# Start-up rework: first image loaded ahead of constants and weights, weight staging moved to other arena buffers, weight split delayed, start-up waits redistributed over the engines

A Trainium2 kernel in raw Bass, reviewed for correctness before it was run.

## The reference

~~~python
import numpy as np
import jax
import jax.numpy as jnp
def _softmax(x, axis=-1):
    return jax.nn.softmax(x, axis=axis)
def _gelu(x):
    return jax.nn.gelu(x, approximate=True)
def _silu(x):
    return jax.nn.silu(x)
def _sigmoid(x):
    return jax.nn.sigmoid(x)
def _layernorm(x, axis=-1, eps=1e-5):
    m = jnp.mean(x, axis=axis, keepdims=True)
    v = jnp.var(x, axis=axis, keepdims=True)
    return (x - m) / jnp.sqrt(v + eps)
def _scatter_add(tgt, idx, src, axis=0):
    return tgt.at[idx].add(src)
def _segment_sum(src, seg, n):
    return jax.ops.segment_sum(src, seg, n)
kernel_name = 'mk_conv_preact_d2_conv_nchw512_33f758'
def setup_inputs(seed: int = 0):
    np.random.seed(seed)
    _w = jnp.asarray
    def _rec_inputs():
        import jax
        import jax.numpy as jnp
        _gk = jax.random.key(seed)
        x = -0.000125 + 0.9999 * jax.random.normal(jax.random.fold_in(_gk, 1), (16, 512, 64, 64), jnp.float32)
        return x
    x = _rec_inputs()
    def _L0_conv_setup():
        import jax, jax.numpy as jnp
        import numpy as np
        KERNEL_SIZE = 5
        EPS = 1e-06
        def spatial_descriptor(x, k):
            b, c, h, w = x.shape
            p = k // 2
            xp = jnp.pad(x, ((0, 0), (0, 0), (p, p), (p, p)))
            corrs = [jnp.sum(x * jax.lax.dynamic_slice(xp, (0, 0, di, dj), (b, c, h, w)), axis=1) for di in range(k) for dj in range(k)]
            return jnp.stack(corrs, axis=1)
        key = jax.random.key(seed)
        k1, k2 = jax.random.split(key)
        b, c, h, w = (16, 512, 64, 64)
        hidden = 512
        input_dim = c + KERNEL_SIZE * KERNEL_SIZE
        x = jax.random.normal(k1, (b, c, h, w), dtype=jnp.float32)
        W = jax.random.normal(k2, (hidden, input_dim), dtype=jnp.float32) * (1.0 / np.sqrt(input_dim))
        bias = jnp.zeros((hidden,), dtype=jnp.float32)
        return {'x': x, 'W': W, 'bias': bias}
    _L0_conv_all = _L0_conv_setup()
    _L0_conv_in = {k: v for k, v in _L0_conv_all.items() if k in ('W', 'bias', )}
    del _L0_conv_all
    def _L1_conv_setup():
        import jax, jax.numpy as jnp
        import numpy as np
        KERNELS = (1, 3, 5, 7, 9, 11, 13)
        def _maxpool_same(x, k):
            if k == 1:
                return x
            return jax.lax.reduce_window(x, -jnp.inf, jax.lax.max, window_dimensions=(1, 1, k, k), window_strides=(1, 1, 1, 1), padding='SAME')
        key = jax.random.key(seed)
        k_x, k_w1, k_b1, k_w2, k_b2 = jax.random.split(key, 5)
        b, c, h, w = (8, 512, 64, 64)
        c16 = c // 16
        x = jax.random.normal(k_x, (b, c, h, w), dtype=jnp.float32)
        w1 = jax.random.normal(k_w1, (c16, c), dtype=jnp.float32) * (1.0 / np.sqrt(c))
        b1 = jax.random.normal(k_b1, (c16,), dtype=jnp.float32) * 0.1
        w2 = jax.random.normal(k_w2, (c, c16), dtype=jnp.float32) * (1.0 / np.sqrt(c16))
        b2 = jax.random.uniform(k_b2, (c,), dtype=jnp.float32, minval=0.0, maxval=6.0)
        return {'x': x, 'w1': w1, 'b1': b1, 'w2': w2, 'b2': b2}
    _L1_conv_all = _L1_conv_setup()
    _L1_conv_in = {k: v for k, v in _L1_conv_all.items() if k in ('w1', 'b1', 'w2', 'b2', )}
    del _L1_conv_all
    return {
        "x": x,
        "L0_conv_W": _L0_conv_in["W"],
        "L0_conv_bias": _L0_conv_in["bias"],
        "L1_conv_w1": _L1_conv_in["w1"],
        "L1_conv_b1": _L1_conv_in["b1"],
        "L1_conv_w2": _L1_conv_in["w2"],
        "L1_conv_b2": _L1_conv_in["b2"],
    }
def reference(x, L0_conv_W, L0_conv_bias, L1_conv_w1, L1_conv_b1, L1_conv_w2, L1_conv_b2):
    import jax
    import jax.numpy as jnp
    def _L0_conv_ref(x, W, bias):
        import jax, jax.numpy as jnp
        import numpy as np
        KERNEL_SIZE = 5
        EPS = 1e-06
        def spatial_descriptor(x, k):
            b, c, h, w = x.shape
            p = k // 2
            xp = jnp.pad(x, ((0, 0), (0, 0), (p, p), (p, p)))
            corrs = [jnp.sum(x * jax.lax.dynamic_slice(xp, (0, 0, di, dj), (b, c, h, w)), axis=1) for di in range(k) for dj in range(k)]
            return jnp.stack(corrs, axis=1)
        k = KERNEL_SIZE
        gs = spatial_descriptor(x, k)
        norm = jnp.sqrt(jnp.sum(gs * gs, axis=1, keepdims=True) + EPS)
        gs = gs / norm
        feat = jnp.concatenate([x, gs], axis=1)
        out = jnp.einsum('bchw,oc->bohw', feat, W) + bias[None, :, None, None]
        return jax.nn.relu(out)
    def _L1_conv_ref(x, w1, b1, w2, b2):
        import jax, jax.numpy as jnp
        import numpy as np
        KERNELS = (1, 3, 5, 7, 9, 11, 13)
        def _maxpool_same(x, k):
            if k == 1:
                return x
            return jax.lax.reduce_window(x, -jnp.inf, jax.lax.max, window_dimensions=(1, 1, k, k), window_strides=(1, 1, 1, 1), padding='SAME')
        b, c, h, w = x.shape
        n_k = len(KERNELS)
        gap = jnp.mean(x, axis=(2, 3))
        hmid = jax.nn.relu(jnp.einsum('bc,ec->be', gap, w1) + b1)
        score = jnp.einsum('be,ce->bc', hmid, w2) + b2
        s = jax.nn.relu(score)
        q_s = jnp.clip(jnp.floor(jax.lax.stop_gradient(s)), 0, n_k - 2).astype(jnp.int32)
        q_b = q_s + 1
        pools = jnp.stack([_maxpool_same(x, k) for k in KERNELS], axis=2)
        s_out = jnp.take_along_axis(pools, q_s[:, :, None, None, None], axis=2)[:, :, 0]
        b_out = jnp.take_along_axis(pools, q_b[:, :, None, None, None], axis=2)[:, :, 0]
        frac_b = (s - q_s.astype(s.dtype))[:, :, None, None]
        frac_s = (q_b.astype(s.dtype) - s)[:, :, None, None]
        return frac_b * b_out + frac_s * s_out + x
    def _gn(v, G=32, eps=1e-5):
        B_, C_, H_, W_ = v.shape
        g = v.reshape(B_, G, C_ // G, H_, W_)
        m = jnp.mean(g, axis=(2, 3, 4), keepdims=True)
        s = jnp.var(g, axis=(2, 3, 4), keepdims=True)
        return ((g - m) / jnp.sqrt(s + eps)).reshape(v.shape)
    def _ln_c(v, eps=1e-6):
        m = jnp.mean(v, axis=1, keepdims=True)
        s = jnp.var(v, axis=1, keepdims=True)
        return (v - m) / jnp.sqrt(s + eps)
    def _ln_t(v, eps=1e-5):
        m = jnp.mean(v, axis=-1, keepdims=True)
        s = jnp.var(v, axis=-1, keepdims=True)
        return (v - m) / jnp.sqrt(s + eps)
    def _to_tokens(v):
        B_, C_, H_, W_ = v.shape
        return v.reshape(B_, C_, H_ * W_).transpose(0, 2, 1)
    def _from_tokens(t, like):
        B_, C_, H_, W_ = like.shape
        return t.transpose(0, 2, 1).reshape(B_, C_, H_, W_)
    x = x + _L0_conv_ref(_gn(x), L0_conv_W, L0_conv_bias)
    x = x + _L1_conv_ref(_gn(x), L1_conv_w1, L1_conv_b1, L1_conv_w2, L1_conv_b2)
    return x
_drawn_inputs = setup_inputs
def setup_inputs(seed=0):
    import zlib
    import numpy as np
    out = dict(_drawn_inputs(seed))
    spreads = {'L0_conv_bias': (0.0, 0.1)}
    factors = {'L1_conv_w1': 7.04, 'L1_conv_b1': 3.854}
    for name, (base, spread) in spreads.items():
        noise = np.random.default_rng([zlib.crc32(name.encode()), seed]).standard_normal(out[name].shape)
        drawn = base * np.exp(spread * noise) if base else spread * noise
        out[name] = jnp.asarray(drawn.astype(out[name].dtype))
    for name, factor in factors.items():
        out[name] = (out[name] * factor).astype(out[name].dtype)
    return out
~~~

## The kernel before

This version passed the check below.

Parts that the change does not touch are left out, as marked.

~~~python
import numpy as np
from contextlib import ExitStack
import concourse.bass as bass
from concourse import mybir
P = 128
C, H, W = 512, 64, 64
PIX = H * W
CT = C // P
ROWS = 8
CH = H // ROWS
CW = ROWS * W
NB = H // 2
PAIRS = ROWS // 2
PRING = 2 * PAIRS
AFTER, SAME, BEFORE = range(3)
KS = 5
D = KS * KS
CG = 16
HID = 32
NCLS = 6
SC = 64.0
EPS = 1e-5
EPS_D = 1e-6
RING = 4
LOWEST = -3.4028234663852886e38
PADY = 2
PADR = 6
REC = 4
MAGIC = 1.5 * 2.0 ** 23
BUFS = 4
TURN = 12
REP = 3 * 32
QUADS = 4
QW = CW // QUADS
def const_arrays():
    p = np.arange(P)
    band = (np.abs(p[:, None] % W - p[None, :] % W) <= KS // 2).astype(np.float32)
    pick = np.zeros((P, 3, 2, QUADS, 32), np.float32)
    for role in range(3):
# ... lines 40 to 50 left out
    ones = np.ones((P, P), np.float32)
    return np.concatenate([band, pick.reshape(P, -1), ssum, gavg, ident, before, ones], axis=1)
CONST_W = P + 3 * 2 * QUADS * 32 + P + 4 * P
def turned_rows():
# ... lines 55 to 61 left out
def build(nc, x, wt, wturn, bias, w1t, b1, w2t, b2, consts, out):
    fp32, fp16, i32 = mybir.dt.float32, mybir.dt.float16, mybir.dt.int32
    ALU, ACT, AX = mybir.AluOpType, mybir.ActivationFunctionType, mybir.AxisListType
    B = x.shape[0]
    NC = B * CT
    NPL = NC * P
    NT = -(-(NC + NCLS - 1) // BUFS) * BUFS
    COLS = min(8, NC // 2)
    assert NT % TURN == 0 and B >= 4 and (B - 2) % 7 == 0 and NC % (2 * COLS) == 0
    nc.disable_value_cache = True
    x_v = x.rearrange("b (t p) h w -> b p t (h w)", p=P)
    wturn_v = wturn.rearrange("a (b n) -> (a b) n", n=C)[0:64, :].rearrange("(m q) n -> m (q n)", q=2)
    out_rows = out.rearrange("b c h w -> (b c) (h w)")
    y_dram = nc.dram_tensor("y_planes", [NPL, PIX], fp32, kind="Internal").ap()
    y_v = y_dram.rearrange("(b t p) n -> b p t n", t=CT, p=P)
    wide_dram = nc.dram_tensor("wide_planes", [NPL, PIX], fp32, kind="Internal").ap()
    wide_v = wide_dram.rearrange("(b t p) n -> b p t n", t=CT, p=P)
    no_out = nc.dram_tensor("no_out", [NT, REC], fp32, kind="Internal").ap()
    rec_dram = nc.dram_tensor("plane_records", [NPL, REC], fp32, kind="Internal").ap()
    ctx = ExitStack()
    with ctx:
        def sem(name):
            return ctx.enter_context(nc.semaphore(name))
        def sb(name, shape, dt):
            return ctx.enter_context(nc.sbuf_tensor(name, shape, dt))
        cst = sb("cst", [P, CONST_W], fp32)
        o = 0
        band = cst[:, o:o + P]; o += P
        pick = cst[:, o:o + 6 * QUADS * 32].rearrange("p (r e t m) -> p r e t m", r=3, e=2, t=QUADS)
        o += 6 * QUADS * 32
        ssum = cst[:, o:o + P]; o += P
        gavg = cst[:, o:o + P]; o += P
        ident = cst[:, o:o + P]; o += P
        before = cst[:, o:o + P]; o += P
        ones = cst[:, o:o + P]; o += P
        bias_sb = sb("bias_sb", [P, CT], fp32)
        epsd = sb("epsd", [P, 1], fp32)
        epsg = sb("epsg", [P, 1], fp32)
        bnx = sb("bnx", [P, CT, CH, 6], fp32)
        bny = sb("bny", [P, CT, CH, 6], fp32)
        aggx = sb("aggx", [P, CT, 2], fp32)
        aggy = sb("aggy", [P, CT, 2], fp32)
        ymv = sb("ymv", [P, B * CT * 2], fp32)
        gm = sb("gm", [P, CT], fp32)
        gd = sb("gd", [P, CT], fp32)
        grs = sb("grs", [P, CT], fp32)
        gbias = sb("gbias", [P, CT], fp32)
        grstd = sb("grstd", [P, CT], fp32)
        ARENA = 50944
        arena = sb("arena", [P, ARENA], fp32)
        pos = [0]
        def take(n):
            pos[0] += n
            assert pos[0] <= ARENA
            return arena[:, pos[0] - n:pos[0]]
        take(2 * CT * PIX)
        gh = take(CT * RING * CW // 2).bitcast(fp16).rearrange("p (t n) -> p t n", t=CT)
        gl = take(CT * RING * CW // 2).bitcast(fp16).rearrange("p (t n) -> p t n", t=CT)
        g32 = take(2 * CW).rearrange("p (s n) -> p s n", s=2)
        bq_off = pos[0]
        bq_at = [0, PAIRS * P, 2 * PAIRS * P]
        bq_all = take(2 * PAIRS * P + PRING * P)
        bq = [bq_all[:, 0:PAIRS * P], bq_all[:, PAIRS * P:2 * PAIRS * P], bq_all[:, 2 * PAIRS * P:]]
        sq = take(QW)
        fn = take(QW)
        fh = take(QW).bitcast(fp16).rearrange("p (s n) -> p s n", s=2)
        fl = take(QW).bitcast(fp16).rearrange("p (s n) -> p s n", s=2)
        tpair = take(CW).bitcast(fp16).rearrange("p (s n) -> p s n", s=2)
        pairs_f = take(CT * ROWS * (W // 2 + 1))
        pairs_m = pairs_f.rearrange("p (t h w) -> p t h w", t=CT, h=ROWS)
        relu = pairs_f[:, 0:2 * CW].rearrange("p (s n) -> p s n", s=2)
        wide_f = take(CT * CW)
        wide = wide_f.rearrange("p (t h w) -> p t h w", t=CT, h=ROWS)
        wh = take(CT * C // 2).bitcast(fp16).rearrange("p (t n) -> p t n", t=CT)
        wl = take(CT * C // 2).bitcast(fp16).rearrange("p (t n) -> p t n", t=CT)
        wd = take(2 * C // 2).bitcast(fp16)
        stage_w = arena[:, CT * PIX:CT * PIX + CT * C].rearrange("p (t n) -> p t n", t=CT)
        stage_d = arena[:, CT * PIX + CT * C:CT * PIX + (CT + 2) * C]
        def xs_quarter(par, q):
            return arena[:, bass.ds(par * (CT * PIX), CT * PIX)]\
                .rearrange("p (t n) -> p t n", t=CT)[:, :, q * (PIX // 4):(q + 1) * (PIX // 4)]
        v = lambda n: take(n)
        pos[0] = (B - 2) % 2 * CT * PIX
        w1_sb = v(CT * HID).rearrange("p (t e) -> p t e", t=CT)
        w2_sb = v(C)
        b1_sb = v(1)
        b2_sb = v(CT)
        pos[0] = 2 * CT * PIX
        sm, sd, sa, sr, scc, sgap = (v(NC) for _ in range(6))
        score, cls, fs, fb, tmp = (v(NC) for _ in range(5))
        hid = v(B)
        onehot = v(NCLS * NC)
        incl = v(NCLS * NC)
        rank = v(NCLS * NC)
        zeros = v(NC)
        tiles, tincl, tbase, tb128 = (v(NCLS) for _ in range(4))
        slot, slot_hi, slot_lo = (v(NC) for _ in range(3))
        plane_i = v(NC).bitcast(i32)
        plane_f = v(NC)
        lane_i = v(P).bitcast(i32)
        lane = v(P)
        at_lane = v(2 * COLS * P).rearrange("p (s j n) -> p s j n", s=2, j=COLS)
        at_tile = v(2 * COLS * NT).rearrange("p (s j n) -> p s j n", s=2, j=COLS)
        empty = v(NT)
        tnum_i = v(NT).bitcast(i32)
        tnum = v(NT)
        sel, unsel = (v(NT) for _ in range(2))
        not_first = v(1)
        tcls = v(NT)
        recs = v(NC * REC).rearrange("p (n e) -> p n e", e=REC)
        assert pos[0] <= 2 * CT * PIX + CT * RING * CW
        pos[0] = 0
        bufs = v(BUFS * PIX).rearrange("p (b n) -> p b n", b=BUFS)
        source = v(2 * (H + 2 * PADY) * W).rearrange("p (s h w) -> p s h w", s=2, w=W)
        hbuf_f = v((H + 2 * PADR) * W)
        hbuf = hbuf_f.rearrange("p (h w) -> p h w", w=W)
        small_f = v(2 * H * (W + 2))
        small = small_f.rearrange("p (s h w) -> p s h w", s=2, h=H)
        big = v(2 * PIX).rearrange("p (s n) -> p s n", s=2)
        half_m = v(36 * W)
        ids = v(NT)
        ids_i = v(NT).bitcast(i32)
        recs_in = v(BUFS * REC).rearrange("p (b e) -> p b e", e=REC)
        diag = v(2 * 2 * P).rearrange("p (s k n) -> p s k n", s=2, k=2)
        cls_i = v(NT).bitcast(i32)
        src_ids = v(NT).bitcast(i32)
        psum = ctx.enter_context(nc.psum_tensor("psum", [P, 8, 512], fp32))
        GRAM0, BANK_A, BANK_N = 4, 6, 7
        s_const = sem("s_const")
        s_wd_in = sem("s_wd_in")
        s_wsplit = sem("s_wsplit")
        x_loaded = [sem(f"x_loaded{q}") for q in range(4)]
        y_stored = [sem(f"y_stored{q}") for q in range(4)]
        s_xagg = sem("s_xagg")
        s_gavg = sem("s_gavg")
        s_gsq = sem("s_gsq")
        s_vchain = sem("s_vchain")
        s_carry_a = sem("s_carry_a")
        s_gh = sem("s_gh")
        s_gl = sem("s_gl")
        s_chunk_used = sem("s_chunk_used")
        s_gram = sem("s_gram")
        s_masked = sem("s_masked")
        s_turned = sem("s_turned")
        s_after = sem("s_after")
        s_pick = sem("s_pick")
        s_sq = sem("s_sq")
        s_norm = sem("s_norm")
        s_root = sem("s_root")
        s_rinv = sem("s_rinv")
        s_fn = sem("s_fn")
        s_th = sem("s_th")
        s_t = sem("s_t")
        grouped = [sem(f"grouped{h}") for h in range(2)]
        s_conv = sem("s_conv")
        s_relu = sem("s_relu")
        s_added = sem("s_added")
        s_y = sem("s_y")
        s_pairs = sem("s_pairs")
        s_middle = sem("s_middle")
        s_wide = sem("s_wide")
        s_order = sem("s_order")
        wide_stored = sem("wide_stored")
        s_ymv = sem("s_ymv")
        s_yagg = sem("s_yagg")
        s_newton = sem("s_newton")
        s_issue = sem("s_issue")
        s_carry = sem("s_carry")
# ... lines 230 to 235 left out
        s_sorted = sem("s_sorted")
        s_recs = sem("s_recs")
        s_rec = sem("s_rec")
        s_recs_clear = sem("s_recs_clear")
        s_onehot = sem("s_onehot")
        s_at = sem("s_at")
        s_placed = sem("s_placed")
        s_pads = sem("s_pads")
        gathered = [sem(f"gathered{b}") for b in range(BUFS)]
        sourced = [sem(f"sourced{b}") for b in range(2)]
        written = [sem(f"written{b}") for b in range(BUFS)]
        s_rows = sem("s_rows")
        s_own = sem("s_own")
        s_pool = sem("s_pool")
        s_diag = sem("s_diag")
        s_mix = sem("s_mix")
        s_first = sem("s_first")
        s_opened = sem("s_opened")
        s_res = sem("s_res")
        block = ctx.enter_context(nc.Block())
        GROUPED = 3 * QUADS * 16
        STATS_CHAIN = 7
        STATS_AT = 4
        def xs(ct, lo, n, par):
            return arena[:, bass.ds(par * (CT * PIX) + (ct * PIX + lo), n)]
        def classed(a):
            return a.rearrange("p (k s) -> p s k", k=8)
        def by_column(a):
            return a.rearrange("p (s k) -> p s k", k=8)
        def gram_parts(t):
            parts, row = [], 2 * t
            while row < min(2 * t + 4, H):
                end = min(2 * t + 4, H, (row // (RING * ROWS) + 1) * RING * ROWS)
                parts.append(((row - 2 * t) * W, (row % (RING * ROWS)) * W, (end - row) * W))
                row = end
            return parts
        @block.sync
        def _(sp):
            sp.dma_start(cst[:, :], consts[:, :]).then_inc(s_const, 16)
            sp.dma_start(bias_sb[:, :], bias.rearrange("(t p) -> p t", p=P),
                         allow_slow_non_contiguous=True).then_inc(s_const, 16)
            for q in range(4):
                sp.dma_start(xs_quarter(0, q), x_v[0, :, :, q * 1024:(q + 1) * 1024]).then_inc(x_loaded[q], 16)
                if q == 0:
                    sp.dma_start(stage_w, wt[0:C, :].rearrange("(t p) n -> p t n", p=P)).then_inc(s_const, 16)
                if q == 1:
                    for rep in range(3):
                        sp.dma_start(stage_d[32 * rep:32 * rep + 32, :], wturn_v).then_inc(s_wd_in, 16)
            sp.wait_ge(s_wsplit, 6)
            sp.wait_ge(s_vchain, 1)
            for q in range(4):
                sp.dma_start(xs_quarter(1, q), x_v[1, :, :, q * 1024:(q + 1) * 1024]).then_inc(x_loaded[q], 16)
            def regroup(i, c):
                n, half = i * CH + c, c % 2
                sp.wait_ge(s_th, n + 1)
                if not (isinstance(i, int) and i == 0 and c < 2):
                    sp.wait_ge(s_conv, (n - 1) * CT)
                for rep, src in ((0, fh), (1, fh), (2, fl)):
                    if rep == 2:
                        sp.wait_ge(s_t, n + 1)
                    for t in range(QUADS):
                        sp.dma_start(tpair[32 * rep:32 * rep + 32, half, t * QW:(t + 1) * QW],
                                     src[32 * t:32 * t + 32, half, :]).then_inc(grouped[half], 16)
            def store(i, q):
                sp.wait_ge(s_y, i * (CH * CT) + (q + 1) * 2 * CT)
                sp.dma_start(y_v[bass.ds(i, 1), :, :, q * 1024:(q + 1) * 1024].rearrange("b p t n -> p (b t) n"),
                             xs_quarter(i % 2, q)).then_inc(y_stored[q], 16)
            def store_wide(i, c):
                sp.wait_ge(s_wide, i * CH + c + 1)
                sp.dma_start(wide_v[bass.ds(i, 1), :, :, c * CW:(c + 1) * CW].rearrange("b p t n -> p (b t) n"),
                             wide_f.rearrange("p (t n) -> p t n", t=CT)).then_inc(wide_stored, 16)
            def load(i, q):
                sp.wait_ge(s_wide, i * CH + 2 * q + 2)
                sp.sem_inc(s_order, 1)
                sp.wait_ge(y_stored[q], (i + 1) * 16)
                sp.dma_start(xs_quarter(i % 2, q),
                             x_v[bass.ds(i + 2, 1), :, :, q * 1024:(q + 1) * 1024].rearrange("b p t n -> p (b t) n"))\
                  .then_inc(x_loaded[q], 16)
            def image(i, prev=True, load_prev=True, load_own=True):
                for c in range(CH):
                    if c >= 2:
                        store_wide(i, c - 2)
                    elif prev:
                        store_wide(i - 1, CH + c - 2)
                    regroup(i, c)
                    if c == 0 and prev:
                        store(i - 1, 3)
                    if c % 2 == 0 and c:
                        store(i, c // 2 - 1)
                    if c < 2 and load_prev:
# ... lines 326 to 459 left out
        def _(act):
            def group_root(k):
                act.wait_ge(s_gavg, 2 * k + 2)
                act.activation(grs[:, :], psum[:, BANK_N, CT:2 * CT], ACT.Sqrt, bias=epsg[:, :]).then_inc(s_gsq, 1)
            def normalise(i, c, cts=range(CT), first=False):
                n0 = (i * CH + c) * CT
# ... lines 466 to 482 left out
                    act.wait_ge(s_middle, chunk)
                if isinstance(n, int) and n < 2:
                    pass
                else:
                    act.wait_ge(s_added, n - 1)
                act.activation(relu[:, o % 2, :], psum[:, o, :], ACT.Relu, bias=bias_sb[:, o:o + 1],
                               scale=1.0 / (SC * SC)).then_inc(s_relu, 1)
            def after(i, c):
                act.wait_ge(s_turned, i * CH + c + 1)
                n = (PAIRS - 1) * P if c == CH - 1 else PAIRS * P
                act.activation(bq[AFTER][:, 0:n], psum[:, BANK_N, 0:n], ACT.Copy).then_inc(s_after, 1)
            def image(i, last):
                for c in range(CH):
                    n = i * CH + c
                    first = isinstance(n, int) and n == 0
                    ahead = (i, c + 3) if c + 3 < CH else None if last else (i + 1, c + 3 - CH)
                    soon = ahead and c + 3 != CH
                    if soon:
                        normalise(*ahead, cts=(0, 1), first=first)
                    act.wait_ge(s_pick, n + 1)
                    act.activation(sq, psum[:, BANK_A, 0:QW], ACT.Square).then_inc(s_sq, 1)
                    if soon:
                        normalise(*ahead, cts=(2,))
                    act.wait_ge(s_norm, n + 1)
                    act.activation(sq, psum[:, BANK_N, 0:QW], ACT.Sqrt, bias=epsd[:, :]).then_inc(s_root, 1)
                    if not first:
                        for o in range(CT):
                            conv_out(n - 1, o)
                    if ahead and not soon:
                        normalise(*ahead, cts=(0, 1))
                    if c + 1 < CH:
                        after(i, c + 1)
                    elif not last:
                        after(i + 1, 0)
                    if ahead:
                        normalise(*ahead, cts=(3,) if soon else (2, 3))
                    if c == STATS_AT and not last:
                        group_root(i + 1)
            act.wait_ge(s_wsplit, 1)
            group_root(0)
            for c in range(3):
                normalise(0, c, first=True)
            after(0, 0)
            image(0, False)
            if B > 2:
                with act.Fori(1, B - 1) as i:
                    image(i, False)
            image(B - 1, True)
            for o in range(CT):
                conv_out(B * CH - 1, o)
            act.wait_ge(s_smm, 2)
            act.activation(sr, psum[:, 1, 0:NC], ACT.Sqrt, bias=epsg[:, :]).then_inc(s_sroot, 1)
            def diagonals(t, u):
                s = u % 2
                act.wait_ge(gathered[u], turns_done(t, u))
                if not (isinstance(t, int) and t < 2):
                    act.wait_ge(s_res, (t - 1) * 8)
                for k in range(2):
                    ins = act.activation(diag[:, s, k, :], ident, ACT.Copy, scale=recs_in[:, u, k + 1:k + 2])
                ins.then_inc(s_diag, 1)
            def first_terms(t, u):
                if not (isinstance(t, int) and t == 0):
                    act.wait_ge(s_res, t * 8)
                with act.If(class_of(t) < NCLS):
                    for b in range(8):
                        act.activation(psum[:, b, :], bufs[:, u, b * CW:(b + 1) * CW], ACT.Identity,
                                       bias=recs_in[:, u, 3:4], scale=recs_in[:, u, 0:1]).then_inc(s_first, 1)
                with act.Else():
                    act.sem_inc(s_first, 8)
                act.wait_ge(s_first, (t + 1) * 8)
                act.wait_ge(s_diag, t + 1)
                act.activation(recs_in[:, u, :], ident[:, 0:REC], ACT.Copy, scale=0.0)
            def results(t, u):
                act.wait_ge(s_diag, t + 1)
                with act.If(class_of(t) < NCLS):
                    for b in range(8):
                        act.wait_ge(s_mix, t * 8 + b + 1)
                        act.activation(bufs[:, u, b * CW:(b + 1) * CW], psum[:, b, :], ACT.Copy).then_inc(s_res, 1)
                with act.Else():
                    act.wait_ge(s_mix, t * 8 + 8)
                    if not (isinstance(t, int) and t == 0):
                        act.wait_ge(s_res, t * 8)
                    act.sem_inc(s_res, 8)
            def class_of(t):
                return act.value_load(cls_i[0:1, bass.ds(t, 1)], min_val=0, max_val=NCLS)
            def turns_done(t, u):
                return (t // BUFS + 1) * 32 if isinstance(t, int) else turns[0](t, u)
            turns = [None]
            def step(t, u):
                if not (isinstance(t, int) and t == 0):
                    results(t - 1, (u - 1) % BUFS)
                first_terms(t, u)
                if not (isinstance(t, int) and t + 1 >= NT):
                    diagonals(t + 1, (u + 1) % BUFS)
            act.wait_ge(s_sorted, 1)
            diagonals(0, 0)
            act.wait_ge(s_opened, 1)
            for u in range(TURN):
                step(u, u % BUFS)
            with act.Fori(1, NT // TURN - 1) as g:
                for u in range(TURN):
                    turns[0] = lambda t, b: (g * (TURN // BUFS) + ((u + 1) // BUFS + 1)) * 32
                    step(g * TURN + u, u % BUFS)
            for u in range(TURN):
                step(NT - TURN + u, u % BUFS)
            results(NT - 1, BUFS - 1)
        @block.vector
        def _(dve):
            def split_conv_weights():
                dve.wait_ge(s_const, 48)
                dve.tensor_scalar(stage_w, stage_w, SC, None, ALU.mult).then_inc(s_wsplit, 1)
                dve.wait_ge(s_wsplit, 1)
                dve.tensor_copy(wh, stage_w).then_inc(s_wsplit, 1)
                dve.wait_ge(s_wsplit, 2)
                dve.tensor_tensor(wl, stage_w, wh, ALU.subtract).then_inc(s_wsplit, 1)
            def split_descriptor_weights():
                dve.wait_ge(s_wd_in, 48)
                dve.tensor_scalar(stage_d[0:REP, :], stage_d[0:REP, :], SC, None, ALU.mult).then_inc(s_wsplit, 1)
                dve.wait_ge(s_wsplit, 4)
                dve.tensor_copy(wd[0:REP, :], stage_d[0:REP, :]).then_inc(s_wsplit, 1)
                dve.wait_ge(s_wsplit, 5)
                dve.tensor_tensor(wd[32:64, :], stage_d[32:64, :], wd[32:64, :], ALU.subtract).then_inc(s_wsplit, 1)
            def x_stats(i, c):
                dve.wait_ge(x_loaded[c // 2], (i + 1) * 16)
                for ct in range(CT):
                    last = dve.bn_stats(bnx[:, ct, c, :], xs(ct, c * CW, CW, i % 2))
                if c == CH - 1:
                    last.then_inc(s_vchain, 1)
            def group_sums(i):
                b = i * STATS_CHAIN
                dve.wait_ge(s_vchain, b + 1)
                dve.sem_inc(s_carry, 1)
                for ct in range(CT):
                    last = dve.bn_aggr(aggx[:, ct, :], bnx[:, ct, :, :].rearrange("p c s -> p (c s)"))
                last.then_inc(s_xagg, 1)
            def group_spreads(i):
                b = i * STATS_CHAIN
                dve.wait_ge(s_xagg, 2 * i + 1)
                dve.wait_ge(s_gavg, 2 * i + 1)
                dve.tensor_copy(gm[:, :], psum[:, BANK_N, 0:CT]).then_inc(s_vchain, 1)
                dve.wait_ge(s_vchain, b + 2)
                dve.tensor_tensor(gd[:, :], aggx[:, :, 0], gm[:, :], ALU.subtract).then_inc(s_vchain, 1)
                dve.wait_ge(s_vchain, b + 3)
                dve.tensor_tensor(gd[:, :], gd[:, :], gd[:, :], ALU.mult).then_inc(s_vchain, 1)
                dve.wait_ge(s_vchain, b + 4)
                dve.tensor_tensor(gd[:, :], gd[:, :], aggx[:, :, 1], ALU.add).then_inc(s_xagg, 1)
            def group_values(i):
                b = i * STATS_CHAIN
# ... lines 631 to 644 left out
            def mask(i, t):
# ... lines 646 to 648 left out
                if t + 1 < NB:
                    dst = arena[:, bq_off + same:bq_off + 2 * before_ - same]\
                        .rearrange("p (r n) -> p r n", r=2)[:, :, 0:P]
                    dve.tensor_tensor(dst.rearrange("p r (k s) -> p r s k", k=8),
                                      psum[:, bank, 0:2 * P].rearrange("p (r s k) -> p r s k", r=2, k=8),
                                      band.rearrange("p (s k) -> p s k", k=8).unsqueeze(1).to_broadcast([P, 2, 16, 8]),
                                      ALU.mult).then_inc(s_masked, 1)
                    return
                dve.tensor_tensor(classed(bq_all[:, same:same + P]), by_column(psum[:, bank, 0:P]),
                                  by_column(band), ALU.mult).then_inc(s_masked, 1)
            def y_stats(i, c, o):
                n = (i * CH + c) * CT + o
# ... lines 661 to 663 left out
            def wide_rows(i, c):
                n = i * CH + c
                y = arena[:, bass.ds(i % 2 * (CT * PIX), CT * PIX)]\
                    .rearrange("p (t h w) -> p t h w", t=CT, w=W)[:, :, c * ROWS:(c + 1) * ROWS, :]
                half = W // 2
# ... lines 669 to 860 left out
            OWN = 20
# ... lines 862 to 925 left out
                    if k != 2:
                        window(rows, rows_mid, small_rows, k)
                    op(inner, sm_[:, :, 0:W], sm_[:, :, 2:W + 2])
                    op(bg, hbuf[:, PADR - 1:PADR - 1 + H, :], hbuf[:, PADR + 1:PADR + 1 + H, :], signal=s_pool)
                assert used[0] <= OWN
                dve.sem_inc(s_own, OWN - used[0])
            def tile(t, u, loaded=32, wide_loaded=None):
                cls_t = dve.value_load(cls_i[0:1, bass.ds(t, 1)], min_val=0, max_val=NCLS)
                def waits():
                    if not (isinstance(t, int) and t < 2):
                        dve.wait_ge(s_mix, (t - 1) * 8)
                    if not (isinstance(t, int) and t == 0):
                        dve.wait_ge(s_pool, t)
                def branch(lo, hi):
                    if lo == hi:
                        waits()
                        if lo == NCLS:
                            dve.sem_inc(s_own, OWN)
                            dve.sem_inc(s_rows, 1)
                            dve.sem_inc(s_pool, 1)
                        else:
                            if lo < 2:
                                dve.wait_ge(gathered[u], loaded)
                            else:
                                dve.wait_ge(sourced[u % 2], (t // 2 + 1) * 16 if wide_loaded is None else wide_loaded)
                            pools(t, u, lo)
                        return
                    mid = (lo + hi) // 2
                    with dve.If(cls_t < mid + 1):
                        branch(lo, mid)
                    with dve.Else():
                        branch(mid + 1, hi)
                branch(0, NCLS)
            dve.memset(epsd[:, :], EPS_D * SC * SC)
            dve.memset(epsg[:, :], EPS)
            for q in range(4):
                for e in range(2):
                    x_stats(0, 2 * q + e)
                if q == 0:
                    split_conv_weights()
                if q == 1:
                    split_descriptor_weights()
            group_sums(0)
            group_spreads(0)
            group_values(0)
            masks_of(0, 0, [[]] * PAIRS)
            image(0, first=True)
            with dve.Fori(1, B - 2) as i:
                image(i)
            image(B - 2, left=1)
            image(B - 1, left=0)
            for o in range(CT):
                y_stats(B - 1, CH - 1, o)
            wide_rows(B - 1, CH - 1)
            keep_stats(B - 1)
            sort_planes()
            for q in range(4):
                dve.wait_ge(y_stored[q], 16 * B)
            for side in (slice(0, PADY), slice(PADY + H, H + 2 * PADY)):
                dve.memset(source[:, :, side, :], LOWEST)
            for side in (slice(0, PADR), slice(PADR + H, H + 2 * PADR)):
                dve.memset(hbuf[:, side, :], LOWEST)
            dve.wait_ge(s_rec, 16)
            for s in range(2):
                dve.memset(small[:, s, :, 0:W + 2:W + 1], LOWEST).then_inc(s_pads, 1)
            dve.wait_ge(s_pads, 2)
            for u in range(TURN):
                tile(u, u % BUFS, (u // BUFS + 1) * 32)
            with dve.Fori(1, NT // TURN) as g:
                for u in range(TURN):
                    tile(g * TURN + u, u % BUFS, (g * (TURN // BUFS) + (u // BUFS + 1)) * 32,
                         (g * (TURN // 2) + (u // 2 + 1)) * 16)
        @block.tensor
        def _(pe):
            def product(dst, w, m, k, nk):
                return pe.matmul(dst, w, m, start=(k == 0), stop=(k == nk - 1))
            def gram(i, t):
                if not (isinstance(i, int) and i == 0 and t < 2):
                    pe.wait_ge(s_masked, i * NB + t - 1)
                own = ((2 * t) % (RING * ROWS)) * W
                for col, ring, n in gram_parts(t):
                    for ct in range(CT):
                        sh, sl = gh[:, ct, own:own + 2 * W], gl[:, ct, own:own + 2 * W]
                        mh, ml = gh[:, ct, ring:ring + n], gl[:, ct, ring:ring + n]
# ... lines 1010 to 1063 left out
                    dst = psum[:, o, :].rearrange("p (s t q) -> p q t s", t=QUADS, q=2)
                    for par in range(2):
                        last = pe.matmul(dst[:, par], wd[0:REP, par * C + o * P:par * C + (o + 1) * P],
                                         src[:, par], start=False, stop=True, skip_group_check=True)
                    last.then_inc(s_conv, 1)
            def group_average(i):
                pe.wait_ge(s_xagg, 2 * i + 1)
                if not (isinstance(i, int) and i == 0):
                    pe.wait_ge(s_after, (i - 1) * CH + STATS_AT + 2)
                pe.matmul(psum[:, BANK_N, 0:CT], gavg, aggx[:, :, 0], start=True, stop=True).then_inc(s_gavg, 1)
            def group_spread(i):
                pe.wait_ge(s_xagg, 2 * i + 2)
                pe.matmul(psum[:, BANK_N, CT:2 * CT], gavg, gd[:, :], start=True, stop=True).then_inc(s_gavg, 1)
            def image(i, last):
                for c in range(CH):
                    nxt = (i, c + 1) if c + 1 < CH else None if last else (i + 1, 0)
                    convs = list(range(CT))
                    picks(i, c)
                    if nxt:
                        pe.wait_ge(s_gl, (i * CH + min(c + 3, CH)) * CT if c + 1 < CH else ((i + 1) * CH + 2) * CT)
                        gram(nxt[0], PAIRS * nxt[1])
                        gram(nxt[0], PAIRS * nxt[1] + 1)
                    if c:
                        tail(i, c - 1)
                    elif not (isinstance(i, int) and i == 0):
                        tail(i - 1, CH - 1)
                    norm(i, c, last)
                    if nxt:
                        gram(nxt[0], PAIRS * nxt[1] + 2)
                        gram(nxt[0], PAIRS * nxt[1] + 3)
                        conv(i, c, convs.pop(0))
                        turn_blocks(*nxt)
                    for n, o in enumerate(convs):
                        conv(i, c, o)
                        if c == STATS_AT and not last and n == 0:
                            group_average(i + 1)
                    if c == STATS_AT and not last:
                        group_spread(i + 1)
            pe.wait_ge(s_wsplit, 6)
            group_average(0)
            group_spread(0)
            for t in range(PAIRS):
                pe.wait_ge(s_gl, (2 if t == PAIRS - 1 else 1) * CT)
                gram(0, t)
            turn_blocks(0, 0)
            image(0, False)
            if B > 2:
                with pe.Fori(0, (B - 2) // 7) as g:
                    for e in range(7):
                        image(g * 7 + (e + 1), False)
            image(B - 1, True)
            tail(B - 1, CH - 1)
            stats = ymv[:, :].rearrange("p (n s) -> p n s", s=2)
            pe.wait_ge(s_relu, B * CH * CT)
            pe.wait_ge(s_sstat, 1)
            pe.matmul(psum[:, 0, 0:NC], gavg, sm, start=True, stop=True).then_inc(s_smm, 1)
            pe.wait_ge(s_sstat, 2)
            pe.matmul(psum[:, 1, 0:NC], gavg, tmp, start=True, stop=True).then_inc(s_smm, 1)
            pe.wait_ge(s_sstat, 3)
            pe.wait_ge(s_w12, 64)
            gap = sgap.rearrange("p (b t) -> p b t", t=CT)
            for ct in range(CT):
                last = product(psum[0:HID, 2, 0:B], w1_sb[:, ct, :], gap[:, :, ct], ct, CT)
            last.then_inc(s_smm, 1)
            pe.wait_ge(s_sstat, 4)
            for ct in range(CT):
                last = pe.matmul(psum[:, 3, ct * B:(ct + 1) * B], w2_sb[0:HID, ct * P:(ct + 1) * P], hid[0:HID, :],
                                 start=True, stop=True)
            last.then_inc(s_smm, 1)
            pe.wait_ge(s_sstat, 5)
            pe.matmul(psum[:, 4, 0:NCLS * NC], before, onehot, start=True, stop=True).then_inc(s_smm, 1)
            pe.matmul(psum[:, 5, 0:NCLS * NC], ones, onehot, start=True, stop=True).then_inc(s_smm, 1)
            def place(g, u):
                pe.wait_ge(s_at, g + 1)
                for j in range(COLS):
                    last = pe.matmul(psum[:, 6, 0:NT], at_lane[:, u, j, :], at_tile[:, u, j, :],
                                     start=isinstance(g, int) and g == 0 and j == 0, stop=True, skip_group_check=True)
                last.then_inc(s_placed, 1)
            place(0, 0)
            place(1, 1)
            if NC // COLS > 2:
                with pe.Fori(1, NC // (2 * COLS)) as h:
                    for u in range(2):
                        place(h * 2 + u, u)
# ... lines 1148 to 1179 left out
def kernel(x, L0_conv_W, L0_conv_bias, L1_conv_w1, L1_conv_b1, L1_conv_w2, L1_conv_b2):
# ... lines 1181 to 1183 left out
    ins = {
        "x": x, "wt": L0_conv_W[:, :C].T, "wturn": L0_conv_W.T[turned_rows()].reshape(D, KS * C),
        "bias": L0_conv_bias, "w1t": L1_conv_w1.T, "b1": L1_conv_b1,
        "w2t": L1_conv_w2.T, "b2": L1_conv_b2, "consts": const_arrays(),
    }
    arrays, args = {}, []
    for name, a in ins.items():
        a = np.ascontiguousarray(a)
        arrays[f"in_{name}"] = a
        args.append(nc.dram_tensor(f"in_{name}", a.shape, mybir.dt.from_np(a.dtype), kind="ExternalInput").ap())
    out = nc.dram_tensor("out", x.shape, mybir.dt.float32, kind="ExternalOutput").ap()
# ... lines 1195 to 1198 left out
~~~

## The change

The start-up path should reach the first group statistics sooner. Image 0 is loaded first, the conv weights are staged in the still unused band buffers and the descriptor weights in the still unused wide-row buffer, so image 1 can load without waiting for the weight split. The split moves behind the first group-norm values on the Vector engine. The Tensor and Scalar engines wait at first only for the constants, and a dummy `Sqrt` loads the activation table early.

~~~diff
--- before.py
+++ after.py
@@ -104,8 +104,9 @@
         ymv = sb("ymv", [P, B * CT * 2], fp32)
         gm = sb("gm", [P, CT], fp32)
         gd = sb("gd", [P, CT], fp32)
         grs = sb("grs", [P, CT], fp32)
+        warm = sb("warm", [P, 1], fp32)
         gbias = sb("gbias", [P, CT], fp32)
         grstd = sb("grstd", [P, CT], fp32)
         ARENA = 50944
         arena = sb("arena", [P, ARENA], fp32)
@@ -134,10 +135,10 @@
         wide = wide_f.rearrange("p (t h w) -> p t h w", t=CT, h=ROWS)
         wh = take(CT * C // 2).bitcast(fp16).rearrange("p (t n) -> p t n", t=CT)
         wl = take(CT * C // 2).bitcast(fp16).rearrange("p (t n) -> p t n", t=CT)
         wd = take(2 * C // 2).bitcast(fp16)
-        stage_w = arena[:, CT * PIX:CT * PIX + CT * C].rearrange("p (t n) -> p t n", t=CT)
-        stage_d = arena[:, CT * PIX + CT * C:CT * PIX + (CT + 2) * C]
+        stage_w = bq_all.rearrange("p (t n) -> p t n", t=CT)
+        stage_d = wide_f[:, 0:2 * C]
         def xs_quarter(par, q):
             return arena[:, bass.ds(par * (CT * PIX), CT * PIX)]\
                 .rearrange("p (t n) -> p t n", t=CT)[:, :, q * (PIX // 4):(q + 1) * (PIX // 4)]
         v = lambda n: take(n)
@@ -187,8 +188,9 @@
         src_ids = v(NT).bitcast(i32)
         psum = ctx.enter_context(nc.psum_tensor("psum", [P, 8, 512], fp32))
         GRAM0, BANK_A, BANK_N = 4, 6, 7
         s_const = sem("s_const")
+        s_wt_in = sem("s_wt_in")
         s_wd_in = sem("s_wd_in")
         s_wsplit = sem("s_wsplit")
         x_loaded = [sem(f"x_loaded{q}") for q in range(4)]
         y_stored = [sem(f"y_stored{q}") for q in range(4)]
@@ -270,22 +272,20 @@
                 row = end
             return parts
         @block.sync
         def _(sp):
+            def load_first(i):
+                for q in range(4):
+                    sp.dma_start(xs_quarter(i, q), x_v[i, :, :, q * 1024:(q + 1) * 1024]).then_inc(x_loaded[q], 16)
+            load_first(0)
             sp.dma_start(cst[:, :], consts[:, :]).then_inc(s_const, 16)
             sp.dma_start(bias_sb[:, :], bias.rearrange("(t p) -> p t", p=P),
                          allow_slow_non_contiguous=True).then_inc(s_const, 16)
-            for q in range(4):
-                sp.dma_start(xs_quarter(0, q), x_v[0, :, :, q * 1024:(q + 1) * 1024]).then_inc(x_loaded[q], 16)
-                if q == 0:
-                    sp.dma_start(stage_w, wt[0:C, :].rearrange("(t p) n -> p t n", p=P)).then_inc(s_const, 16)
-                if q == 1:
-                    for rep in range(3):
-                        sp.dma_start(stage_d[32 * rep:32 * rep + 32, :], wturn_v).then_inc(s_wd_in, 16)
-            sp.wait_ge(s_wsplit, 6)
+            sp.dma_start(stage_w, wt[0:C, :].rearrange("(t p) n -> p t n", p=P)).then_inc(s_wt_in, 16)
+            for rep in range(3):
+                sp.dma_start(stage_d[32 * rep:32 * rep + 32, :], wturn_v).then_inc(s_wd_in, 16)
             sp.wait_ge(s_vchain, 1)
-            for q in range(4):
-                sp.dma_start(xs_quarter(1, q), x_v[1, :, :, q * 1024:(q + 1) * 1024]).then_inc(x_loaded[q], 16)
+            load_first(1)
             def regroup(i, c):
                 n, half = i * CH + c, c % 2
                 sp.wait_ge(s_th, n + 1)
                 if not (isinstance(i, int) and i == 0 and c < 2):
@@ -517,9 +517,10 @@
                     if ahead:
                         normalise(*ahead, cts=(3,) if soon else (2, 3))
                     if c == STATS_AT and not last:
                         group_root(i + 1)
-            act.wait_ge(s_wsplit, 1)
+            act.wait_ge(s_const, 32)
+            act.activation(warm[:, :], band[:, 0:1], ACT.Sqrt)
             group_root(0)
             for c in range(3):
                 normalise(0, c, first=True)
             after(0, 0)
@@ -588,9 +589,9 @@
             results(NT - 1, BUFS - 1)
         @block.vector
         def _(dve):
             def split_conv_weights():
-                dve.wait_ge(s_const, 48)
+                dve.wait_ge(s_wt_in, 16)
                 dve.tensor_scalar(stage_w, stage_w, SC, None, ALU.mult).then_inc(s_wsplit, 1)
                 dve.wait_ge(s_wsplit, 1)
                 dve.tensor_copy(wh, stage_w).then_inc(s_wsplit, 1)
                 dve.wait_ge(s_wsplit, 2)
@@ -960,15 +961,13 @@
             dve.memset(epsg[:, :], EPS)
             for q in range(4):
                 for e in range(2):
                     x_stats(0, 2 * q + e)
-                if q == 0:
-                    split_conv_weights()
-                if q == 1:
-                    split_descriptor_weights()
             group_sums(0)
             group_spreads(0)
             group_values(0)
+            split_conv_weights()
+            split_descriptor_weights()
             masks_of(0, 0, [[]] * PAIRS)
             image(0, first=True)
             with dve.Fori(1, B - 2) as i:
                 image(i)
@@ -1098,15 +1097,16 @@
                         if c == STATS_AT and not last and n == 0:
                             group_average(i + 1)
                     if c == STATS_AT and not last:
                         group_spread(i + 1)
-            pe.wait_ge(s_wsplit, 6)
+            pe.wait_ge(s_const, 32)
             group_average(0)
             group_spread(0)
             for t in range(PAIRS):
                 pe.wait_ge(s_gl, (2 if t == PAIRS - 1 else 1) * CT)
                 gram(0, t)
             turn_blocks(0, 0)
+            pe.wait_ge(s_wsplit, 6)
             image(0, False)
             if B > 2:
                 with pe.Fori(0, (B - 2) // 7) as g:
                     for e in range(7):
~~~

## The check

The check is the build for the chip, then a run in the instruction-level simulator with its race detector on. The run must end, and the outputs must be finite and agree with the reference within bounds. The ways it can end:

A. it passes
B. a data race: two accesses to the same memory (SBUF, PSUM or DRAM) that nothing orders, a PSUM bank conflict among them
C. a semaphore race: a wait that different increments can meet, or an increment or clear that is not ordered with a wait and can change what the wait sees
D. deadlock or hang: instructions wait on each other for ever, whether the build finds the cycle, the simulator stops, or the run times out
E. NaN or inf turns up in an output or on the way
F. wrong values: finite, but they differ from the reference by more than the check allows
G. a read of memory that was never written or still holds another tile's data, or an access out of bounds
H. the build refuses the kernel: no space, an operand or instruction that the hardware rules do not allow, or a check of the builder such as low-precision accumulation
I. the chip stops the program with an error

## The review, before the run

**`stage_w` in `bq_all` (highest risk).** `bq_all` holds 2·4·128 + 8·128 = 2048 columns, exactly CT·C = 2048, so the rearrange to `[128, 4, 512]` fits.
- The staging DMA writes it, and the Vector engine reads it after `dve.wait_ge(s_wt_in, 16)`. Only one DMA increments that semaphore.
- The next writers are the masks (SAME and BEFORE blocks) and the Scalar engine's `after(0, 0)` (AFTER blocks).
- The masks follow the splits in Vector order. `split_descriptor_weights` waits for `s_wsplit` 4 and 5, which the third increment (the last read of `stage_w`) must precede.
- `after(0, 0)` waits for `s_turned` 1. That increment comes from `turn_blocks(0, 0)`, which transposes masked blocks. Those blocks are produced only after the splits, so the Scalar write is ordered too.

**`stage_d` in `wide_f`.** It uses 1024 of 2048 columns, partitions 0–95.
- Three DMAs add 48 to `s_wd_in`, and the Vector engine waits for 48.
- The next writer is the wide-row work of image 0. It needs conv results, and the Tensor engine starts `image(0, False)` only after `pe.wait_ge(s_wsplit, 6)`.
- `store_wide` reads the buffer only after `s_wide`.

**Image 1 load.** The SP queue dropped `s_wsplit` 6 and keeps `sp.wait_ge(s_vchain, 1)`.
- The parity-1 half holds no staging any more, so nothing there has to be protected.
- `s_vchain` 1 comes from the last `bn_stats` of image 0, after all four `x_loaded` waits for 16. The second increments therefore cannot satisfy those Vector waits. Formerly `s_vchain` 1 already came after the sixth split, so this ordering is not weaker.

**Constants.** `s_const` now totals 32 (cst and bias).
- The Tensor and Scalar engines both wait for the full 32 before using `gavg`, `ident`, `pick`, `bias_sb` or `band`.
- The Vector engine no longer waits for `s_const`, yet `mask` reads `band`. It reaches that point through `s_gavg` in `group_spreads`, incremented by a matmul issued after the Tensor engine's `s_const` wait. The old code relied on the same kind of transitive order.
- A wait for 48 in unshown code would hang. None is visible, and the one shown was moved to `s_wt_in`.

**Conv weights.** On the Tensor engine, `wh`, `wl` and `wd` are read only behind the moved `s_wsplit` 6. The earlier group averages, grams and turns use only constants, `aggx`, `gd`, `gh`, `gl` and band blocks. `s_wsplit` still receives exactly six increments, all from the Vector engine.

**Deadlock.** The splits wait only for DMAs already issued. Tensor `gram(0, 2)` and `gram(0, 3)` wait for masks behind the splits, and the splits wait for nothing from the Tensor engine. The Scalar engine's three initial `normalise` calls need group values, which precede the splits. There is no cycle.

**`epsg` and `epsd`.** Their memsets precede the Vector instruction that increments `s_xagg`. `group_root(0)` waits for `s_gavg` 2, which depends on it, so dropping the Scalar wait on `s_wsplit` loses nothing.

**Warm-up.** `warm` is written once and never read. Its input `band[:, 0:1]` is loaded and holds 0 or 1. Omitting bias is already done with `Square`.

**Space.** Arena 203,776 B, cst 6,144 B and the small tensors come to about 212.1 KB per partition with `warm`. The Trainium skill's SBUF page gives about 208 KiB usable (212,992 B), so a few hundred bytes remain.

**PSUM.** `BANK_N` keeps its order: average, Vector read, spread, Scalar root, then `turn_blocks`, reached through the normalised chunks.

**Numerics.** The split arithmetic is unchanged.

The place that deserves the least trust is the reuse of `bq_all`, together with any unshown GpSimd start-up code that might touch `bq_all` or `wide_f`.

Chances: A 91%, B 3%, C 1%, D 2%, E 0.5%, F 1%, G 0.5%, H 1%, I 0%.

Forecast: A

## The result

The version passed the check. It also gave the right result on a Trainium2 chip.

## An earlier try

An earlier version of this change failed with a semaphore race:

~~~text
SemaphoreRace: DVE (I-12492) waits for semaphore $104 x_loaded0 >= 16, which can be met by SP (I-52) (incremented it to 16) and also by SP (I-62) (incremented it to 32): on hardware the wait may pass after either.
~~~

From that version to this one:

~~~diff
--- before.py
+++ after.py
@@ -99,18 +99,19 @@
         epsg = sb("epsg", [P, 1], fp32)
         bnx = sb("bnx", [P, CT, CH, 6], fp32)
         bny = sb("bny", [P, CT, CH, 6], fp32)
         aggx = sb("aggx", [P, CT, 2], fp32)
         aggy = sb("aggy", [P, CT, 2], fp32)
         ymv = sb("ymv", [P, B * CT * 2], fp32)
         gm = sb("gm", [P, CT], fp32)
         gd = sb("gd", [P, CT], fp32)
         grs = sb("grs", [P, CT], fp32)
+        warm = sb("warm", [P, 1], fp32)
         gbias = sb("gbias", [P, CT], fp32)
         grstd = sb("grstd", [P, CT], fp32)
         ARENA = 50944
         arena = sb("arena", [P, ARENA], fp32)
         pos = [0]
         def take(n):
             pos[0] += n
             assert pos[0] <= ARENA
             return arena[:, pos[0] - n:pos[0]]
@@ -276,18 +277,19 @@
                 for q in range(4):
                     sp.dma_start(xs_quarter(i, q), x_v[i, :, :, q * 1024:(q + 1) * 1024]).then_inc(x_loaded[q], 16)
             load_first(0)
             sp.dma_start(cst[:, :], consts[:, :]).then_inc(s_const, 16)
             sp.dma_start(bias_sb[:, :], bias.rearrange("(t p) -> p t", p=P),
                          allow_slow_non_contiguous=True).then_inc(s_const, 16)
             sp.dma_start(stage_w, wt[0:C, :].rearrange("(t p) n -> p t n", p=P)).then_inc(s_wt_in, 16)
             for rep in range(3):
                 sp.dma_start(stage_d[32 * rep:32 * rep + 32, :], wturn_v).then_inc(s_wd_in, 16)
+            sp.wait_ge(s_vchain, 1)
             load_first(1)
             def regroup(i, c):
                 n, half = i * CH + c, c % 2
                 sp.wait_ge(s_th, n + 1)
                 if not (isinstance(i, int) and i == 0 and c < 2):
                     sp.wait_ge(s_conv, (n - 1) * CT)
                 for rep, src in ((0, fh), (1, fh), (2, fl)):
                     if rep == 2:
                         sp.wait_ge(s_t, n + 1)
@@ -511,19 +513,19 @@
                     if c + 1 < CH:
                         after(i, c + 1)
                     elif not last:
                         after(i + 1, 0)
                     if ahead:
                         normalise(*ahead, cts=(3,) if soon else (2, 3))
                     if c == STATS_AT and not last:
                         group_root(i + 1)
             act.wait_ge(s_const, 32)
-            act.activation(grs[:, :], band[:, 0:CT], ACT.Sqrt)
+            act.activation(warm[:, :], band[:, 0:1], ACT.Sqrt)
             group_root(0)
             for c in range(3):
                 normalise(0, c, first=True)
             after(0, 0)
             image(0, False)
             if B > 2:
                 with act.Fori(1, B - 1) as i:
                     image(i, False)
             image(B - 1, True)
~~~

## Which parts matter

Each of these was run through the same check:

- the change without its part at lines 274 to 287 (from `sp.dma_start(cst[:, :], consts[:, :]).then_inc(s_const, 16)`) of the kernel before: failed with a semaphore race ("SemaphoreRace: Activation (I-6154) waits for semaphore $100 s_const >= 32, which can be met by SP (I-52) (incremented it to 16), SP (I-53) (incremented it to 32) and also by SP (I-53) (incremented it to 32), SP (I-55) (incremented it to 48): on hardware the wait may pass after either.")
- the change without its part at lines 521 to 592 (from `act.wait_ge(s_wsplit, 1)`) of the kernel before: deadlocked ("DeadlockException: Deadlock detected! / simulate(): machine quiescent with 64 timeline(s) still parked — deadlock: /   core 0 I-1081: parked on SemWait { wait: SyncWait { sync_type: semaphore, id: 117, ant_name: Some("s_gh"), wait_mode: sem_ge_imm, wait_value: Some(1), wait_reg: None }, receive_overhead_ns: 35 }")
- the change without its part at lines 1102 to 1109 (from `pe.wait_ge(s_wsplit, 6)`) of the kernel before: deadlocked ("DeadlockException: Deadlock detected! / simulate(): machine quiescent with 30 timeline(s) still parked — deadlock: /   core 0 I-1081: parked on SemWait { wait: SyncWait { sync_type: semaphore, id: 117, ant_name: Some("s_gh"), wait_mode: sem_ge_imm, wait_value: Some(1), wait_reg: None }, receive_overhead_ns: 35 }")

## Why

**Loading image 1.** Each image adds 16 to `x_loaded[q]`, and `x_stats(0, c)` waits for 16. In the earlier try, `load_first(1)` had no wait before it. The check stopped on "x_loaded0 >= 16, which can be met by SP (I-52) (incremented it to 16) and also by SP (I-62) (incremented it to 32)". Counting the DMAs from I-52 gives four quarters of image 0, `cst`, the bias, `stage_w` and three copies of `stage_d`. The next one is quarter 0 of image 1, which is I-62.

The restored `sp.wait_ge(s_vchain, 1)` closes this. `x_stats` raises `s_vchain` only at `c == CH - 1`, after the Vector engine has passed all its image-0 waits on `x_loaded`. The old wait for six splits is no longer needed there, because no weights are staged in the second image's half of the arena.

The same diff also moved the warm-up result from `grs` to `warm`. The message does not concern that write, and keeping `grs` alone was not run.

**Counting the constants.** `s_const` now receives exactly two increments, and Scalar and Tensor wait for the full 32. With the SP part left out, the weight DMA still raised `s_const` to 48. The check reported that `s_const >= 32` could be met by I-52 with I-53, or by I-53 with I-55. With Scalar and Tensor waiting for 32, the weight DMA therefore could not stay on `s_const` with nothing ordering its increment. By the code, that variant would also leave `dve.wait_ge(s_wt_in, 16)` without any increment, but the race was reported first.

**Moving the Tensor wait.** The Vector order is now `group_sums(0)`, `group_spreads(0)`, `group_values(0)`, then the splits. `group_spreads(0)` waits for `s_gavg` to reach 1, and `group_average(0)` on Tensor raises it. With `pe.wait_ge(s_wsplit, 6)` left in front of `group_average(0)`, Tensor waits for splits that stand behind a Vector wait on Tensor. That run deadlocked. The parked instruction it names waits on `s_gh`, which fits a stall before the first normalised data but does not itself name the cycle.

In the final code `pe.wait_ge(s_const, 32)` stands there instead. The wait for six splits comes just before `image(0, False)`, ahead of the shown use of `wd`.

**The Scalar wait and the split's wait.** These were left out together, and that run also deadlocked. `dve.wait_ge(s_const, 48)` cannot be met when the total is 32. In addition, `act.wait_ge(s_wsplit, 1)` would stand before `group_root(0)`. If the left-out body of `group_values` waits for that root, Scalar and Vector wait on each other before the split is reached. The joint run does not separate the two.

**Staging in `bq_all` and `wide_f`.** `bq_all` has 1024 + 1024 columns, exactly `CT * C`. Its last reader as staging is the subtraction that makes `wl`. `dve.wait_ge(s_wsplit, 4)` follows it on the same engine and comes before `masks_of`. The Scalar copy into `bq[AFTER]` waits for `s_turned`; the body of `turn_blocks` is left out, and by the review's account its blocks come from the masks. `stage_d` takes 1024 of the 2048 columns of `wide_f`, and the wide rows come later in Vector order, in image 0. The passing check agrees with this, but no variant that drops one of these orderings was run.

**Band without a Vector wait on the constants.** `mask` reads `band`. The order runs from Tensor's `s_const` wait through `group_average(0)` and `s_gavg` to `group_spreads(0)`. The race detector accepted it.

No run shown measures whether start-up became shorter, or what the warm-up `Sqrt` alone contributes.

## On a chip

This version also gave the right result on a Trainium2 chip, so for that run nothing is left open about its values. The Trainium skill's DMA page says that two DMAs in flight on one semaphore can let a wait pass before the first has landed, which is what the `s_vchain` wait keeps from happening on `x_loaded` between images 0 and 1. No timing is shown, so the gain in start-up is not established.

## The review in hindsight

The forecast was right. The deciding step was the one on the image 1 load: "`s_vchain` 1 comes from the last `bn_stats` of image 0, after all four `x_loaded` waits for 16. The second increments therefore cannot satisfy those Vector waits." The earlier try, without the `s_vchain` wait, failed on `x_loaded0`. The counts of 32 for `s_const` and 16 for `s_wt_in` were also right, and the run without the SP part shows that a third increment on `s_const` breaks the waits for 32.

One real gap remains. The review says that "the splits wait for nothing from the Tensor engine". That holds for the waits inside the splits, but in Vector order they stand behind `group_spreads(0)`, which waits for `s_gavg` from Tensor. The review does not say that moving the Tensor wait was therefore required. The printed code shows this. With the splits behind `group_spreads(0)`, a Tensor wait for `s_wsplit` before `group_average(0)` closes a cycle through `s_gavg`, and leaving the wait there deadlocked. The review named `bq_all` as the least trusted place, but the failures shown all came from semaphore counts and the placement of waits.

## What to carry to other kernels

When a load is moved earlier, check every semaphore it shares with an earlier load. If a consumer still waits for the first count, a second DMA that nothing orders after the first load's completion or after that wait makes the wait ambiguous, even when the two destinations do not overlap: hold it, as here, until that wait has passed, or give it another semaphore. When a producer is moved later in its engine's order, check every wait on it: a wait that stands before a step which the producer's engine now needs first closes a cycle, and it may be moved no further than the first use of what it protects. If a DMA joins or leaves a semaphore, recount every wait on it, since waiting for two out of three increments that nothing orders is a race and waiting for more than the total never ends.
